# A change to a kernel

A Trainium2 kernel in raw Bass. Each change is traced through the code before it is run; then its result is given, and at the end why.

## The inputs

From the reference program:

~~~python
kernel_name = 'mk_seq_postln_d1_jaxref_r8_00a292'
~~~

The reference program's inputs, by name, type and shape:

~~~text
L0_attn_x: float32 [8, 512, 128]
L0_attn_W_in: float32 [128, 288]
L0_attn_w_conv: float32 [4, 1, 288]
L0_attn_b_conv: float32 [288]
L0_attn_theta: float32 [1, 1, 32, 4, 4]
L0_attn_decay_slopes: float32 [28]
L0_attn_anchor_slopes: float32 [4]
L0_attn_score_scale: float32 [32]
L0_attn_deriv_logits: float32 [3]
L0_attn_norm_scale: float32 [32]
L0_attn_W_re: float32 [16, 4]
L0_attn_W_im: float32 [16, 4]
L0_attn_W_out: float32 [128, 128]
L0_ffn_Wqkv: float32 [6, 128, 3072]
L0_ffn_q_scale: float32 [6, 64]
L0_ffn_k_scale: float32 [6, 64]
L0_ffn_Wo: float32 [6, 1024, 128]
L0_ffn_ln_g: float32 [6, 128]
L0_ffn_ln_b: float32 [6, 128]
L0_ffn_W1: float32 [6, 128, 682]
L0_ffn_b1: float32 [6, 682]
L0_ffn_W2: float32 [6, 341, 128]
L0_ffn_b2: float32 [6, 128]
~~~

## The kernel

This version passes the check below. Parts that the changes do not touch are left out, as marked.

~~~python
from contextlib import ExitStack
import numpy as np
import concourse.bass as bass
from concourse import mybir
F32 = mybir.dt.float32
BF16 = mybir.dt.bfloat16
F32R = mybir.dt.float32r
I32 = mybir.dt.int32
ALU = mybir.AluOpType
ACT = mybir.ActivationFunctionType
AX = mybir.AxisListType
P = 128
B, L, D = 8, 512, 128
TILES = L // P
K, H, M = 32, 4, 4
TAPS = 4
# ... lines 17 to 21 left out
DEPTH, HEADS, DH, WIN = 6, 16, 64, 32
DEPTH_RUN = DEPTH
INNER = HEADS * DH
PAIRS = HEADS // 2
HID = int(D * 4 * 2 / 3)
CHUNKS = [(c, min(P, HID - c)) for c in range(0, HID, P)]
PAD = WIN + 1
# ... lines 29 to 31 left out
def constants():
    f = np.float32
    ident = np.eye(P, dtype=f)
# ... lines 35 to 63 left out
        self.sem, self.names, self.at = sem, names, 0
# ... lines 65 to 76 left out
    def __init__(self, sem, per=1):
        self.sem, self.per = sem, per
# ... lines 79 to 88 left out
    for _ in range(3):
# ... lines 90 to 95 left out
def state_space_layer(nc, a, XT, X1T, ident):
    ORDER = [c + 4 * i for c in range(4) for i in range(2)]
    with ExitStack() as ctx:
        def sb(name, shape, dt=F32):
            return ctx.enter_context(nc.sbuf_tensor("a_" + name, shape, dt))
        def sem(name):
            return ctx.enter_context(nc.semaphore("a_" + name))
        bank = [ctx.enter_context(nc.psum_tensor(f"a_bank{i}", [P, 512], F32)) for i in range(8)]
        xin, xtok = sb("xin", [P, B, L]), sb("xtok", [P, B, TILES, D])
        w_in, w_out = sb("w_in", [P, TOTAL]), sb("w_out", [P, D])
        taps, bias = sb("taps", [P, 3, TAPS]), sb("bias", [P, 3])
        theta, logit = sb("theta", [P, P, M]), sb("logit", [P, 3])
        top, weights, total = sb("top", [P, 1]), sb("weights", [P, 3]), sb("total", [P, 1])
# ... lines 109 to 158 left out
        PROJ, VALUES, SPREAD, OUT = {2: 0, 0: 1, 1: 0}, 1, 2, 3
        CUM, MAPPED, SQUARES = [4, 5], 6, 7
# ... lines 161 to 172 left out
        def ways(engine, own, r, feat, sums, norm):
# ... lines 174 to 178 left out
            def before(steps, name, need=True):
# ... lines 180 to 203 left out
        def _(sp):
# ... lines 205 to 210 left out
        def _(dve):
# ... lines 212 to 239 left out
            dve.tensor_scalar(time_w[:, :], time_w[:, :], soft[:, 8:9], None, ALU.mult).then_inc(vector_ready, 1)
            dve.tensor_scalar(w16[:, 0:4], w16[:, 0:4], nscale[:, 0:1], None, ALU.mult)
            dve.tensor_scalar(w16[:, 4:8], w16[:, 4:8], nscale[:, 1:2], None, ALU.mult).then_inc(vector_ready, 1)
# ... lines 243 to 252 left out
            def body(r, feat, sums, norm):
                after, before, do = ways(dve, dve_s, r, feat, sums, norm)
# ... lines 255 to 341 left out
        def _(act):
# ... lines 343 to 346 left out
            act.activation(soft[:, 1:2], soft[:, 0:1], ACT.Exp, scale=-1.0).then_inc(scalar_ready, 1)
# ... lines 348 to 350 left out
            act.activation(time_w[:, :], time_w[:, :], ACT.Exp, scale=-1.0).then_inc(scalar_ready, 1)
            act.wait_ge(setup_done, 1)
            def body(r, feat, sums, norm):
                after, before, do = ways(act, act_s, r, feat, sums, norm)
# ... lines 355 to 366 left out
                def whole_turns(t):
# ... lines 368 to 370 left out
                    do(f"feat_whole{t}", lambda: act.activation(whole[:, t % 2, :], phase[:, t % 2, :], ACT.Identity, bias=magic[:, 0:1]))
                def sin_cos(t):
                    after(dve_s, f"feat_turn_abs{t}")
                    do(f"feat_sin{t}", lambda: act.activation(sin[:, t, :], turn[:, t % 2, :], ACT.Sin, scale=-TWO_PI))
                    do(f"feat_cos{t}", lambda: act.activation(cos[:, t, :], turn_abs[:, t % 2, :], ACT.Sin, scale=-TWO_PI, bias=quarter[:, 0:1]))
# ... lines 376 to 381 left out
                do("feat_values", lambda: act.activation(values[:, :, :].rearrange("p t c -> p (t c)"), bank[VALUES][:, :], ACT.Identity))
# ... lines 383 to 395 left out
                before(dve_s, f"feat_im{TILES - 1}", feat)
                do("feat_g", lambda: act.activation(g_tok[:, :, :].rearrange("p t c -> p (t c)"), bank[VALUES][:, :], ACT.Identity))
# ... lines 398 to 402 left out
                do("norm_stored", lambda: act.activation(slot(XT, r, 2)[:, PAD:], bank[OUT][:, :], ACT.Identity))
                do("norm_kept", lambda: act.activation(slot(X1T, r, 2), bank[OUT][:, :], ACT.Identity))
# ... lines 405 to 413 left out
        def _(pe):
# ... lines 415 to 420 left out
            def body(r, feat, sums, norm):
                after, before, do = ways(pe, pe_s, r, feat, sums, norm)
# ... lines 423 to 425 left out
                def cumulate(k):
# ... lines 427 to 429 left out
                    def products():
                        for t in range(TILES):
                            cols, rows = slice(P * t, P * t + P), slice(P * c, P * c + P)
                            mm = pe.matmul(bank[CUM[k % 2]][:, cols], moments[:, t, rows], late[:, 0:P], start=True, stop=(t == 0))
                            if t:
                                earlier = tiles_before[:, t - 2, rows] if t >= 2 else moments[:, 0, rows]
                                mm = pe.matmul(bank[CUM[k % 2]][:, cols], earlier, late[:, P:2 * P], start=False, stop=True)
                        return mm
# ... lines 438 to 446 left out
                def turn_tiles(name, to, source):
                    def products():
                        for t in range(TILES):
                            mm = pe.transpose(bank[to][:, P * t:P * t + P], source(t), ident[:, :])
                        return mm
                    do(name, products)
                def out_products():
                    for t in range(TILES):
                        mm = pe.matmul(bank[OUT][:, P * t:P * t + P], yg[:, P * t:P * t + P], w_out[:, :], start=True, stop=True)
                    return mm
                before(act_s, "feat_g", feat)
                before(act_s, "feat_z1", feat)
                project(0)
                project(2)
                before(act_s, "sum_num6", sums)
                before(dve_s, f"feat_im{TILES - 1}", sums)
                before(pool_s, "feat_before1", sums)
# ... lines 464 to 466 left out
                before(act_s, "sum_num7", sums)
                cumulate(1)
                before(dve_s, "sum_yg", sums)
# ... lines 470 to 477 left out
                before(act_s, "norm_kept", norm)
                do("norm_out", out_products)
                before(dve_s, "sum_ms", sums)
# ... lines 481 to 484 left out
                before(dve_s, "feat_den", feat)
# ... lines 486 to 503 left out
        def _(pool):
            pool.sem_inc(pool_s.sem, ONE)
            def body(r, feat, sums, norm):
                after, before, do = ways(pool, pool_s, r, feat, sums, norm)
# ... lines 508 to 512 left out
                def phases(t):
# ... lines 514 to 516 left out
                    else:
                        before(dve_s, f"feat_turn{t + 2}", feat)
                    do(f"feat_phase{t}", lambda: pool.tensor_tensor(
                        phase[:, t % 2, :].rearrange("p (c m) -> p c m", m=M), theta[:, :, :],
                        values[:, t, :].unsqueeze(2).to_broadcast([P, P, M]), ALU.mult))
# ... lines 522 to 534 left out
def attention_layers(nc, a, XT, ident):
    with ExitStack() as ctx:
        def sb(name, shape, dt=F32):
            return ctx.enter_context(nc.sbuf_tensor("b_" + name, shape, dt))
# ... lines 539 to 541 left out
        scores = ctx.enter_context(nc.psum_tensor("b_scores", [P, 2, 512], F32))
        turned = [ctx.enter_context(nc.psum_tensor(f"b_turned{i}", [P, 4, P], F32)) for i in range(2)]
        mix = ctx.enter_context(nc.psum_tensor("b_mix", [P, 2, 512], F32))
        wqk = sb("wqk", [P, 2 * INNER])
        w_hi, w_lo = sb("w_hi", [P, 2 * INNER], F32R), sb("w_lo", [P, 2 * INNER], F32R)
        wvT, wo = sb("wvT", [DH, HEADS, D]), sb("wo", [DH, HEADS, D])
        wvo = sb("wvo", [P, HEADS, D])
        w1_wide = 2 * HID + P - CHUNKS[-1][1]
        w1_hi, w1_lo = sb("w1_hi", [P, w1_wide], F32R), sb("w1_lo", [P, w1_wide], F32R)
        w2 = sb("w2", [P, len(CHUNKS), D])
        vectors, vec = sb("vectors", [P, DEPTH, 9]), sb("vec", [P, 9])
        B1, B1_GATE, LN_G, LN_B, B2 = 0, 3, 6, 7, 8
        rope, qk_scale = sb("rope", [P, TILES, 2, 2, DH]), sb("qk_scale", [P, 2, 2, DH])
        table = sb("table", [P, TILES, 2, 2, DH])
        mask = sb("mask", [P, 2, 512], BF16)
        ident16 = sb("ident16", [P, P], BF16)
        xs = sb("xs", [P, 2, WIN + P])
        doubled = sb("doubled", [P, 2, TILES, 2, 2 * WIN])
# ... lines 560 to 565 left out
        qT, kT = sb("qT", [P, PAIRS, P]), sb("kT", [P, 2, PAIRS, 2, WIN + P])
        top, total = sb("top", [P, HEADS]), sb("total", [P, HEADS])
        prob, probT = sb("prob", [P, HEADS, 2 * WIN]), sb("probT", [P, PAIRS, P])
        y = sb("y", [P, PAIRS, 2, P])
        xn_hi, xn_lo = sb("xn_hi", [P, L], F32R), sb("xn_lo", [P, L], F32R)
        hid = sb("hid", [P, 3, L])
        mask32 = hid[:, 0:2, :]
        xf, xn, xnT = hid[:, 0, :], hid[:, 1, :].rearrange("p (t d) -> p t d", d=D), hid[:, 2, :]
# ... lines 574 to 583 left out
        low_staged = event("low_staged")
        tokens_doubled = event("tokens_doubled")
        qk_projected = event("qk_projected", 4)
        squared = event("squared", 4)
        rotated = event("rotated", 4)
        squares_summed = event("squares_summed", 4)
        norm_step = event("norm_step", 4)
        logged, rooted = event("logged"), event("rooted")
        rope_summed, normed = event("rope_summed", 4), event("normed", 4)
# ... lines 593 to 595 left out
        top_found, subtracted = event("top_found", 2), event("subtracted", 2)
        exped = event("exped", 2)
        totalled, inverted, weighed = event("totalled", 2), event("inverted"), event("weighed", 2)
        p_turned, p_placed = event("p_turned", 2), event("p_placed", 2)
        keys_turned, keys_placed = event("keys_turned"), event("keys_placed")
        mixed, placed = event("mixed", 4), event("placed", 4)
        attn_projected, attn_added = event("attn_projected"), event("attn_added")
        f_staged, f_turned, f_copied = event("f_staged"), event("f_turned"), event("f_copied")
        f_norm_step, f_normed = event("f_norm_step", 4), event("f_normed")
        f_back, f_scaled = event("f_back"), event("f_scaled", 2)
# ... lines 606 to 609 left out
        f_out, f_added = event("f_out"), event("f_added")
        flat = lambda x: x[:, :, :].rearrange("p c t -> p (c t)")
        gate_in = [scores[:, 0, :], flat(turned[0]), scores[:, 0, :]]
        value_in = [scores[:, 1, :], flat(turned[1]), scores[:, 1, :]]
        def wait(engine, ev, rounds, part=None):
            engine.wait_ge(ev.sem, ev.value(rounds, part))
        def lags(t, prev, new):
            return new, (new or t < 1) and (prev or t >= 1), (new or t < 2) and (prev or t >= 2)
        def norm_columns(prev, t, cur, n, it):
            return slice(0 if cur else 32, 32 + TILES if prev and t == 3 else 32), n if cur else it * TILES
# ... lines 620 to 634 left out
        def at_slot(x, s):
            return XT[x, s, :] if isinstance(s, int) else XT[x, bass.ds(s, 1), :].rearrange("p o t -> p (o t)")
        b1 = a["b1"]
        fixed = [(rope[:, :, :, :, :].rearrange("p t q c d -> p (t q c d)"), a["rope"]),
                 (mask32[:, :, :].rearrange("p n c -> p (n c)"), a["mask"]),
                 (vectors[:, :, LN_G], a["ln_g"]), (vectors[:, :, LN_B], a["ln_b"]), (vectors[:, :, B2], a["b2"])]
        for c, (c0, rows) in enumerate(CHUNKS):
# ... lines 642 to 645 left out
        def _(sp):
# ... lines 647 to 650 left out
            with sp.Fori(0, DEPTH_RUN) as layer:
# ... lines 652 to 654 left out
                wait(sp, tables_made, layer - 1)
                sp.dma_start(qk_scale[:, :, :, :].rearrange("p q c d -> p (q c d)"),
                             one(a["qk_scale"]).rearrange("o p n -> p (o n)")).then_inc(scale_loaded.sem, 16)
                wait(sp, wvo_made, layer - 1)
                sp.dma_start(wvT[:, :, :], one(a["WvT"]).rearrange("o p h n -> p (o h) n")).then_inc(wvo_loaded.sem, 16)
                sp.dma_start(wo[:, :, :], one(a["Wo"]).rearrange("o (h p) n -> p (o h) n", p=DH)).then_inc(wvo_loaded.sem, 16)
                wait(sp, weights_split, layer)
                sp.dma_start(wqk[:, 0:2 * HID], one(a["W1"]).rearrange("o p n -> p (o n)")).then_inc(w1_loaded.sem, 16)
                wait(sp, f_out, layer * B - 1)
                sp.dma_start(w2[:, 0:2, :], a["W2"][bass.ds(layer, 1), 0:2 * P].rearrange("o (c p) n -> p (o c) n", p=P)).then_inc(w2_loaded.sem, 16)
# ... lines 665 to 671 stand in the diff
                dve.sem_inc(ev.sem, 2 * ev.per)
            for x in (w1_hi, w1_lo):
                dve.memset(x[:, 2 * HID:].bitcast(F32), 0.0)
            dve.memset(vectors[:, :, :], 0.0).then_inc(fixed_made.sem, 1)
            dve.memset(kT[:, 0, :, :, :].rearrange("p c n t -> p (c n t)"), 0.0)
            dve.memset(kT[:, 1, :, :, :].rearrange("p c n t -> p (c n t)"), 0.0).then_inc(fixed_made.sem, 1)
            dve.wait_ge(fixed_loaded.sem, 16 * len(fixed))
            dve.tensor_copy(ident16[:, :], ident[:, :])
            dve.tensor_copy(mask[:, :, :], mask32[:, :, :]).then_inc(fixed_made.sem, 1)
            def make_vec(layer):
                rd = layer * B - 1
                for ev in (hidden, f_scaled, gated):
                    wait(dve, ev, rd)
                src = vectors[:, layer, :] if isinstance(layer, int) else vectors[:, bass.ds(layer, 1), :].rearrange("p o c -> p (o c)")
                dve.tensor_copy(vec[:, :], src).then_inc(vec_made.sem, 1)
                wait(dve, vec_made, layer)
            def make_b2(layer):
                dve.tensor_copy(b2[:, :], vec[:, B2:B2 + 1]).then_inc(b2_made.sem, 1)
                wait(dve, b2_made, layer)
            def body(layer, it, s, before, older, first, new, ahead, following, second=False):
                prev = before is not None
                if first:
                    dve.wait_ge(qkv_loaded.sem, layer * 16 + 16)
                    wait(dve, qk_projected, it * TILES - 1)
                    for j in range(4):
                        cols = slice(512 * j, 512 * j + 512)
# ... lines 698 to 701 left out
                    wait(dve, rotated, it * TILES - 1)
                    for q in range(2):
                        for c in range(2):
                            tb = dve.tensor_tensor(table[:, :, q, c, :], rope[:, :, q, c, :],
                                                   qk_scale[:, q, c, :].unsqueeze(1).to_broadcast([P, TILES, DH]), ALU.mult)
                    tb.then_inc(tables_made.sem, 1)
                    wait(dve, tables_made, layer)
                    if not prev:
                        make_vec(layer)
                        make_b2(layer)
                for t in range(TILES):
                    cur, l1, l2 = lags(t, prev, new)
                    n = it * TILES + t
                    i = t % 2
                    def add_attention():
                        if (new or t < 3) and (prev or t >= 3):
                            wait(dve, attn_projected, n - 3)
                            at = PAD + P * ((t - 3) % TILES)
                            x = at_slot(slice(0, P), s if t >= 3 else before)[:, at:at + P]
                            dve.tensor_tensor(x, x, mix[:, 0, 0:P], ALU.add).then_inc(attn_added.sem, 1)
                    if cur:
                        wait(dve, qk_turned, n - 2)
                        for j in range(4):
                            kind = j // 2
                            wait(dve, squared, n, j)
                            heads = proj[j % 2][:, :].rearrange("p (h c d) -> p h c d", c=2, d=DH // 2)
                            cos = table[:, t, kind, 0, :].rearrange("p (c d) -> p c d", c=2).unsqueeze(1).to_broadcast([P, 8, 2, DH // 2])
                            sin = table[:, t, kind, 1, :].rearrange("p (c d) -> p c d", c=2).unsqueeze(1).to_broadcast([P, 8, 2, DH // 2])
                            dve.tensor_tensor(qk[:, i, j, :].rearrange("p (h c d) -> p h c d", c=2, d=DH // 2), heads, cos, ALU.mult)
                            wait(dve, rope_summed, n - 1, j)
                            dve.tensor_tensor(other[:, j, :].rearrange("p (h c d) -> p h c d", c=2, d=DH // 2),
                                              heads[:, :, ::-1, :], sin, ALU.mult).then_inc(rotated.sem, 1)
                            for k in (() , (0, 1), (), (2, 3))[j]:
                                dve.tensor_reduce(ss[:, 8 * k:8 * k + 8], sq[:, k, :].rearrange("p (h d) -> p h d", d=DH),
                                                  AX.X, ALU.add).then_inc(squares_summed.sem, 1)
                        wait(dve, squares_summed, n)
                    cols, round = norm_columns(prev, t, cur, n, it)
                    if prev and t == 3:
                        wait(dve, f_copied, it - 1)
                        for k in range(TILES):
                            st = dve.bn_stats(stats[:, k, :], xn[:, k, :])
# ... lines 743 to 751 left out
                    if cur or prev and t == 3:
                        x, y, h = ss[:, cols], inv[:, i, cols], half[:, cols]
                        dve.scalar_tensor_tensor(out=x, in0=x, scalar=1e-24, in1=x, op0=ALU.max, op1=ALU.max).then_inc(norm_step.sem, 1)
                    add_attention()
                    if older is not None and t == 0:
                        wait(dve, f_out, it - 2)
                        z = at_slot(slice(0, P), older)[:, PAD:]
                        dve.scalar_tensor_tensor(out=z, in0=mix[:, 1, :], scalar=b2[:, 0:1], in1=z,
# ... lines 760 to 763 left out
                    half_heads = lambda x, j: x[:, 8 * j:8 * j + 8]
                    wide = lambda x, j: half_heads(x, j).unsqueeze(2).to_broadcast([P, 8, 2 * WIN])
                    s3 = [scores[:, j, :].rearrange("p (h k) -> p h k", k=2 * WIN) for j in range(2)]
                    if l1:
                        for j in range(2):
                            wait(dve, scored, n - 1, j)
                            dve.tensor_reduce(half_heads(top, j), s3[j], AX.X, ALU.max).then_inc(top_found.sem, 1)
                    if cur or prev and t == 3:
                        wait(dve, rooted, round)
                        dve.scalar_tensor_tensor(out=h, in0=y, scalar=-0.5, in1=y, op0=ALU.mult, op1=ALU.mult).then_inc(norm_step.sem, 1)
                        wait(dve, norm_step, round, 1)
                        dve.tensor_tensor(h, h, x, ALU.mult).then_inc(norm_step.sem, 1)
                        wait(dve, norm_step, round, 2)
                        dve.scalar_tensor_tensor(out=y, in0=h, scalar=1.5, in1=y, op0=ALU.add, op1=ALU.mult).then_inc(norm_step.sem, 1)
                    if prev and t == 3:
                        wait(dve, norm_step, round, 3)
                        dve.scalar_tensor_tensor(out=shift[:, :], in0=mv[:, :, 0], scalar=-1.0, in1=inv[:, i, 32:],
                                                 op0=ALU.mult, op1=ALU.mult).then_inc(f_norm_step.sem, 1)
                    def hide(c):
                        rows = CHUNKS[c][1]
                        wait(dve, gated, it - 1, c)
                        wait(dve, f_value, it - 1, c)
                        dve.scalar_tensor_tensor(out=hid[0:rows, c, :], in0=value_in[c][0:rows], scalar=vec[0:rows, B1 + c:B1 + c + 1],
                                                 in1=hid[0:rows, c, :], op0=ALU.add, op1=ALU.mult).then_inc(hidden.sem, 1)
                    if l1:
                        for j in range(2):
                            wait(dve, top_found, n - 1, j)
                            wait(dve, p_turned, n - 2)
                            dve.tensor_tensor(half_heads(prob, j), s3[j], wide(top, j), ALU.subtract).then_inc(subtracted.sem, 1)
# ... lines 793 to 804 stand in the diff
                        for c in range(len(CHUNKS)):
                            hide(c)
                        if first:
                            make_vec(layer)
                    if first and t == 3:
                        dve.wait_ge(w1_loaded.sem, layer * 16 + 16)
                        dve.tensor_copy(w1_hi[:, 0:2 * HID], wqk[:, 0:2 * HID]).then_inc(w1_split.sem, 1)
                        wait(dve, w1_split, layer, 0)
                        dve.tensor_tensor(w1_lo[:, 0:2 * HID], wqk[:, 0:2 * HID], w1_hi[:, 0:2 * HID].bitcast(F32), ALU.subtract).then_inc(w1_split.sem, 1)
            rounds(dve, body)
        @blk.scalar
        def _(act):
            for ev in (staged, logged, rooted, squared, qk_placed, carried, exped, p_placed, keys_placed, placed, wvo_placed, f_staged, f_copied, f_normed, f_scaled, gated):
                act.sem_inc(ev.sem, 2 * ev.per)
            act.preload_act_table_set("natural_log_exp_and_others")
            wait(act, fixed_made, 0)
            def body(layer, it, s, before, older, first, new, ahead, following, second=False):
                prev = before is not None
                for t in range(TILES):
                    cur, l1, l2 = lags(t, prev, new)
                    n = it * TILES + t
                    i = t % 2
                    def stage(t, s):
                        n = it * TILES + t
                        wait(act, tokens_doubled, n - 2)
                        wait(act, low_staged, n - 2)
                        wait(act, qk_projected, n - 2)
                        for h in range(2):
                            ch = slice(DH * h, DH * h + DH)
                            at = PAD - WIN + P * (t % TILES) - h
                            cp = act.activation(xs[ch, t % 2, :], at_slot(ch, s)[:, at:at + WIN + P], ACT.Identity)
                        cp.then_inc(staged.sem, 1)
                        wait(act, staged, n, 0)
                        act.activation(x_hi[:, t % 2, :], xs[:, t % 2, WIN:], ACT.Identity).then_inc(staged.sem, 1)
                    def square(j, t):
                        n = it * TILES + t
                        wait(act, qk_projected, n, j)
                        wait(act, squares_summed, n - 1, j)
                        act.activation(sq[:, j, :], proj[j % 2][:, :], ACT.Square).then_inc(squared.sem, 1)
                    def place_qk(p):
                        o, j = (t - 1) % 2, TURNS[p]
                        wait(act, qk_turned, n - 1, p)
                        pairs = slice(4 * (j % 2), 4 * (j % 2) + 4)
                        if j < 2:
                            cp = act.activation(qT[:, pairs, :], turned[j % 2][:, :, :], ACT.Identity)
                        else:
                            for h in range(2):
                                ch = slice(DH * h, DH * h + DH)
                                cp = act.activation(kT[ch, o, pairs, h, WIN:], turned[j % 2][ch, :, :], ACT.Identity)
                        cp.then_inc(qk_placed.sem, 1)
                    def place(j):
# ... lines 856 to 859 left out
                        act.activation(y[:, :, h, WIN * w0:WIN * w0 + 2 * WIN].rearrange("p c (w q) -> p w c q", q=WIN),
                                       mix[:, h, :].rearrange("p (w c q) -> p w c q", w=2, q=WIN), ACT.Identity).then_inc(placed.sem, 1)
                    def open_gate(c):
                        rows = CHUNKS[c][1]
                        wait(act, f_gate, it - 1, c)
                        act.activation(hid[0:rows, c, :], gate_in[c][0:rows], ACT.Gelu,
                                       bias=vec[0:rows, B1_GATE + c:B1_GATE + c + 1]).then_inc(gated.sem, 1)
                    if cur and t == 0 and not ahead:
                        stage(0, s)
                        square(0, 0)
                        square(1, 0)
                    if l1:
                        place_qk(0)
                        place_qk(1)
                    if cur and t < TILES - 1:
                        stage(t + 1, s)
                    elif cur and following is not None:
                        stage(TILES, following)
# ... lines 878 to 883 stand in the diff
                    if l2:
# ... lines 885 to 897 stand in the diff
                        act.activation(log[:, cols], ss[:, cols], ACT.Ln).then_inc(logged.sem, 1)
                        wait(act, logged, round)
                        wait(act, normed, round - 2)
                        act.activation(inv[:, i, cols], log[:, cols], ACT.Exp, scale=-0.5).then_inc(rooted.sem, 1)
                    if l1:
                        o = (t - 1) % 2
                        wait(act, qk_placed, n - 1)
                        act.activation(kT[:, 1 - o, :, :, 0:WIN].rearrange("p c n t -> p (c n) t"),
                                       kT[:, o, :, :, P:].rearrange("p c n t -> p (c n) t"), ACT.Identity).then_inc(carried.sem, 1)
                    if prev and t == 3:
                        wait(act, f_norm_step, it - 1)
                        for k in range(TILES):
                            cp = act.activation(xn[:, k, :], xn[:, k, :], ACT.Identity, scale=inv[:, i, 32 + k:33 + k], bias=shift[:, k:k + 1])
                        cp.then_inc(f_normed.sem, 1)
# ... lines 912 to 941 stand in the diff
                            wait(act, wvo_made, layer, j)
                            act.activation(wvo[:, 4 * j:4 * j + 4, :], turned[j % 2][:, :, :], ACT.Identity).then_inc(wvo_placed.sem, 1)
# ... lines 944 to 950 stand in the diff
                    n, i = it * TILES + t, t % 2
# ... lines 952 to 962 stand in the diff
                        tokens = xs[:, i, WIN * w:WIN * w + 2 * WIN].unsqueeze(1).to_broadcast([P, 2, 2 * WIN])
                        cp = pool.tensor_copy(doubled[:, i, w, :, :], tokens)
                    cp.then_inc(tokens_doubled.sem, 1)
                    for j in range(4):
                        wait(pool, rotated, n, j)
                        pool.tensor_tensor(qk[:, i, j, :], qk[:, i, j, :], other[:, j, :], ALU.add).then_inc(rope_summed.sem, 1)
                        if j == 1 and (t < TILES - 1 or following is not None):
                            stage_low(t + 1)
                    wait(pool, norm_step, n)
                    for j in TURNS:
                        wait(pool, rope_summed, n, j)
# ... lines 974 to 979 stand in the diff
            for ev in (qk_projected, qk_turned, scored, p_turned, keys_turned, mixed, attn_projected, wvo_made,
                       f_turned, f_back, f_gate, f_value, f_out):
                pe.sem_inc(ev.sem, 2 * ev.per)
            wait(pe, fixed_made, 0)
            def body(layer, it, s, before, older, first, new, ahead, following, second=False):
                prev = before is not None
                for t in range(TILES):
                    cur, l1, l2 = lags(t, prev, new)
                    n = it * TILES + t
                    l3 = (new or t < 3) and (prev or t >= 3)
                    i = t % 2
                    def project(j, t):
                        n, i = it * TILES + t, t % 2
                        cols = slice(512 * j, 512 * j + 512)
                        if first and t == 0:
                            wait(pe, weights_split, layer, 2 * j + 1)
                        if j == 0:
                            wait(pe, low_staged, n)
                        if j >= 2:
                            wait(pe, rotated, n, j - 2)
                        elif j == 1:
                            wait(pe, rotated, n - 1, 3)
                        else:
                            wait(pe, rotated, n - 1, 2)
# ... lines 1004 to 1006 left out
                    def turn_qk(p):
                        j = TURNS[p]
                        wait(pe, normed, n - 1, p)
                        if p >= 2:
                            wait(pe, qk_placed, n - 1, p - 2)
                        elif p == 0:
                            wait(pe, keys_placed, n - 1)
                        elif l3:
                            wait(pe, p_placed, n - 3)
                        if p < 2 and prev and t == 0:
# ... lines 1017 to 1024 stand in the diff
                    def mix_windows(w0):
                        for w in (w0, w0 + 1):
                            for h in range(2):
                                half = slice(DH * h, DH * h + DH)
                                if w0 and w == w0:
                                    wait(pe, placed, n - 2, h)
                                mm = pe.matmul(mix[:, h, 256 * (w - w0):256 * (w - w0) + 256].rearrange("p (c q) -> p c q", q=WIN),
                                               keys[half, (t - 2) % TILES, w, :], probT[half, :, WIN * w:WIN * w + WIN],
                                               start=True, stop=True)
                                if w > w0:
                                    mm.then_inc(mixed.sem, 1)
                    def score(j):
# ... lines 1037 to 1039 left out
                        wait(pe, subtracted, n - 2, j)
                        if prev and t == 0:
# ... lines 1042 to 1044 left out
                        for c in range(4):
                            for w in range(TILES):
                                q = slice(WIN * w, WIN * w + WIN)
                                mm = pe.matmul(scores[q, j, P * c:P * c + P].rearrange("p (n k) -> p n k", n=2), qT[:, 4 * j + c, q],
                                               kT[:, (t - 1) % 2, 4 * j + c, :, WIN * w:WIN * w + 2 * WIN],
                                               start=False, stop=True, skip_group_check=True)
                        mm.then_inc(scored.sem, 1)
                    def map_heads(h, pairs=range(PAIRS)):
                        if first and t == 3:
                            wait(pe, wvo_placed, layer)
                        wait(pe, placed, n - 3, 2 + h)
                        for c in pairs:
                            mm = pe.matmul(mix[:, 0, 0:P], wvo[:, 2 * c + h, :], y[:, c, h, :],
                                           start=(h == 0 and c == 0), stop=(h == 1 and c == PAIRS - 1))
                        if h and c == PAIRS - 1:
                            mm.then_inc(attn_projected.sem, 1)
                    def feed():
                        wait(pe, w1_split, layer - 1 if first else layer)
                        wait(pe, f_scaled, it - 1, 0)
                        wait(pe, subtracted, n - 1 if l1 else it * TILES - 1)
                        for c, (c0, _) in enumerate(CHUNKS):
                            if c == 1:
                                wait(pe, f_scaled, it - 1)
                                wait(pe, keys_placed, n if new else it * TILES - 1)
# ... lines 1069 to 1071 left out
                            for out, at in ((gate_in[c], HID + c0), (value_in[c], c0)):
                                pe.matmul(out, w1_hi[:, at:at + P], xn_hi[:, :], start=True, stop=False)
                                pe.matmul(out, w1_lo[:, at:at + P], xn_hi[:, :], start=False, stop=False)
                            if c == 1:
                                wait(pe, f_low, it - 1)
                            for low in ((), (0, 1), (2,))[c]:
                                b0 = CHUNKS[low][0]
                                pe.matmul(gate_in[low], w1_hi[:, HID + b0:HID + b0 + P], xn_lo[:, :], start=False, stop=True).then_inc(f_gate.sem, 1)
                                pe.matmul(value_in[low], w1_hi[:, b0:b0 + P], xn_lo[:, :], start=False, stop=True).then_inc(f_value.sem, 1)
                    if cur and t == 0 and not ahead:
                        project(0, 0)
                        project(1, 0)
                    if l1:
                        turn_qk(0)
                        turn_qk(1)
                    if l3:
                        map_heads(0)
                    if older is not None and t == 0:
                        wait(pe, placed, n - 3 if l3 else (it - 1) * TILES - 1)
                        pe.wait_ge(w2_loaded.sem, (layer - 1 if first or second else layer) * 32 + 32)
                        for c, (c0, rows) in enumerate(CHUNKS):
# ... lines 1093 to 1098 stand in the diff
                    if l1:
                        turn_qk(2)
                        turn_qk(3)
                    if l3:
                        map_heads(1)
                    if l2:
                        for j in range(2):
                            wait(pe, weighed, n - 2, j)
                            wait(pe, qk_placed, n - 1 if l1 else n - 2, 2 + j)
                            for c in range(4):
                                pr = prob[:, 8 * j + 2 * c:8 * j + 2 * c + 2, :].rearrange("p h k -> p (h k)")
                                mm = pe.transpose(turned[j][:, c, :], pr, ident[:, :])
                            mm.then_inc(p_turned.sem, 1)
                    if l1:
                        score(0)
                        score(1)
                    if l2:
# ... lines 1116 to 1121 stand in the diff
                    if cur and (t < TILES - 1 or following is not None):
                        project(0, t + 1)
                        project(1, t + 1)
                    if cur:
                        wait(pe, tokens_doubled, n)
                        if l2:
                            wait(pe, p_placed, n - 2, 0)
                        elif l1:
                            wait(pe, qk_placed, n - 1, 2)
# ... lines 1131 to 1142 stand in the diff
                        for k in range(TILES):
                            mm = pe.transpose(turned[1][:, k, :], xn[:, k, :], ident[:, :])
                        mm.then_inc(f_back.sem, 1)
                    if l2:
                        mix_windows(2)
                    if prev and t == 3:
                        feed()
                    if first and t == 2:
                        pe.wait_ge(wvo_loaded.sem, layer * 32 + 32)
                        for j in range(4):
                            if j >= 2:
# ... lines 1154 to 1161 stand in the diff
                                mm = pe.matmul(turned[j % 2][:, c, :], wvT[:, 4 * j + c, :], wo[:, 4 * j + c, :], start=True, stop=True)
                            mm.then_inc(wvo_made.sem, 1)
            rounds(pe, body)
def final_norm(nc, a, XT, X1T, ident, out):
    with ExitStack() as ctx:
        def sb(name, shape, dt=F32):
            return ctx.enter_context(nc.sbuf_tensor("c_" + name, shape, dt))
        def sem(name):
            return ctx.enter_context(nc.semaphore("c_" + name))
        bank = [ctx.enter_context(nc.psum_tensor(f"c_bank{i}", [P, TILES, D], F32)) for i in range(2)]
        total, tok = sb("total", [P, 2, L]), sb("tok", [P, 2, TILES, D])
        stats, mv = sb("stats", [P, TILES, 6]), sb("mv", [P, TILES, 2])
        dev, eps, pause = sb("dev", [P, TILES]), sb("eps", [P, 1]), sb("pause", [P, 1])
        added, turned, deviation = sem("added"), sem("turned"), sem("deviation")
# ... lines 1176 to 1181 left out
        def _(dve):
            dve.sem_inc(steps.sem, ONE + len(steps.names))
            dve.memset(eps[:, :], LN_EPS)
            with dve.Fori(0, B // 2) as s2:
# ... lines 1186 to 1189 left out
                for q in range(2):
                    s = s2 * 2 + q
                    dve.wait_ge(turned, s + 3)
# ... lines 1193 to 1200 left out
                    for t in range(TILES):
                        step(dve.tensor_scalar(tok[:, q, t, :], bank[q][:, t, :], mv[:, t, 0:1], dev[:, t:t + 1],
                                               ALU.subtract, ALU.mult), f"norm{t}{q}", False)
        @blk.gpsimd
        def _(pool):
            pool.sem_inc(turned, 2)
            with pool.Fori(0, B // 2) as s2:
                for q in range(2):
                    s = s2 * 2 + q
                    pool.wait_ge(turned, s + 1)
                    pool.tensor_tensor(total[:, q, :], XT[:, bass.ds(s, 1), PAD:].rearrange("p o t -> p (o t)"),
                                       X1T[:, bass.ds(s, 1), :].rearrange("p o t -> p (o t)"), ALU.add).then_inc(added, 1)
        @blk.scalar
        def _(act):
            with act.Fori(0, B // 2) as s2:
                for q in range(2):
                    act.wait_ge(steps.sem, steps.count(s2 + 1, f"mean{TILES - 1}{q}"))
                    act.activation(dev[:, :], mv[:, :, 1], ACT.Sqrt, bias=eps[:, 0:1]).then_inc(deviation, 1)
        @blk.tensor
        def _(pe):
            with pe.Fori(0, B // 2) as s2:
                for q in range(2):
# ... lines 1223 to 1225 left out
                    for t in range(TILES):
                        mm = pe.transpose(bank[q][:, t, :], total[:, q, P * t:P * t + P], ident[:, :])
                    mm.then_inc(turned, 1)
        @blk.sync
        def _(sp):
# ... lines 1231 to 1239 left out
def build(nc, a, out, layers=True):
    with ExitStack() as ctx:
        XT = ctx.enter_context(nc.sbuf_tensor("XT", [P, B, SPAN], F32))
        X1T = ctx.enter_context(nc.sbuf_tensor("X1T", [P, B, L], F32))
        ident = ctx.enter_context(nc.sbuf_tensor("ident", [P, P], F32))
        state_space_layer(nc, a, XT, X1T, ident)
        if layers:
            attention_layers(nc, a, XT, ident)
        final_norm(nc, a, XT, X1T, ident, out)
def lay_out(x):
# ... lines 1250 to 1253 left out
    back = np.concatenate([qk[..., DH // 2:], qk[..., :DH // 2]], -1)
    qk = np.stack([qk, back], 2)
    W2 = g["L0_ffn_W2"]
    d = dict(
# ... lines 1258 to 1264 left out
        WvT=f(g["L0_ffn_Wqkv"][:, :, 2 * INNER:].reshape(DEPTH, D, HEADS, DH).transpose(0, 3, 2, 1)), qk_scale=f(np.broadcast_to(qk.reshape(DEPTH, 1, -1), (DEPTH, P, qk[0].size))),
# ... lines 1266 to 1269 left out
def kernel(**inputs):
# ... lines 1271 to 1276 left out
    out = nc.dram_tensor("out_dram", (B, L, D), F32, kind="ExternalOutput").ap()
# ... lines 1278 to 1280 left out
~~~

## The check

Each version is built for the chip and then run in the instruction-level simulator with its race detector on. The run must end, and the outputs must be finite and agree with the reference within bounds. A version can fail by a data race, a semaphore race, a deadlock, NaN or inf, wrong values, a read of memory that it has not written, or a refusal by the build. The simulator fills memory that was never written with NaN and refuses most reads of bytes that still belong to an earlier tile.

## Change 1, to the kernel above

~~~diff
--- before.py
+++ after.py
@@ -665,7 +665,7 @@
                 sp.dma_start(w2[0:CHUNKS[2][1], 2, :], a["W2"][bass.ds(layer, 1), 2 * P:HID].rearrange("o p n -> p (o n)")).then_inc(w2_loaded.sem, 16)
         @blk.vector
         def _(dve):
-            credit = (rotated, squares_summed, norm_step, top_found, subtracted, totalled, inverted, weighed,
+            credit = (rotated, squares_summed, norm_step, top_found, subtracted, totalled, inverted,
                       attn_added, f_norm_step, hidden, f_added, tables_made, vec_made, b2_made, fixed_made,
                       weights_split, w1_split, f_low)
             for ev in credit:
@@ -793,12 +793,12 @@
                     if l1:
                         for j in range(2):
                             wait(dve, exped, n - 1, j)
+                            if j == 0:
+                                wait(dve, weighed, n - 2)
                             dve.tensor_reduce(half_heads(total, j), half_heads(prob, j), AX.X, ALU.add).then_inc(totalled.sem, 1)
                         wait(dve, totalled, n - 1)
                         dve.reciprocal(total[:, :], total[:, :]).then_inc(inverted.sem, 1)
                         wait(dve, inverted, n - 1)
-                        for j in range(2):
-                            dve.tensor_tensor(half_heads(prob, j), half_heads(prob, j), wide(total, j), ALU.mult).then_inc(weighed.sem, 1)
                     if prev and t == 3:
                         wait(dve, f_scaled, it - 1)
                         dve.tensor_tensor(xn_lo[:, :], xnT, xn_hi[:, :].bitcast(F32), ALU.subtract).then_inc(f_low.sem, 1)
@@ -878,6 +878,9 @@
                     if cur:
                         square(2, t)
                         square(3, t)
+                    if prev and t == 3:
+                        wait(act, f_turned, it - 1)
+                        act.activation(xn[:, :, :].rearrange("p t d -> p (t d)"), mix[:, 1, :], ACT.Identity).then_inc(f_copied.sem, 1)
                     if l1:
                         place_qk(2)
                         place_qk(3)
@@ -885,13 +888,6 @@
                         for j in range(2):
                             wait(act, p_turned, n - 2, j)
                             act.activation(probT[:, 4 * j:4 * j + 4, :], turned[j][:, :, :], ACT.Identity).then_inc(p_placed.sem, 1)
-                    if prev and t == 2:
-                        wait(act, attn_added, it * TILES - 1)
-                        wait(act, f_out, it - 2)
-                        for h in range(2):
-                            ch = slice(DH * h, DH * h + DH)
-                            cp = act.activation(xf[ch, :], at_slot(ch, before)[:, PAD - h:PAD - h + L], ACT.Identity)
-                        cp.then_inc(f_staged.sem, 1)
                     if cur or prev and t == 3:
                         cols, round = norm_columns(prev, t, cur, n, it)
                         wait(act, norm_step, round, 0)
@@ -912,30 +908,42 @@
                     if l2:
                         place(0)
                         place(1)
+                    def scale_norm(x):
+                        wait(act, f_back, it - 1)
+                        act.activation(x, flat(turned[1]), ACT.Identity, scale=vec[:, LN_G:LN_G + 1],
+                                       bias=vec[:, LN_B:LN_B + 1]).then_inc(f_scaled.sem, 1)
+                    if prev and t == 3:
+                        scale_norm(xn_hi[:, :])
                     if l1:
                         for j in range(2):
                             wait(act, subtracted, n - 1, j)
                             act.activation(prob[:, 8 * j:8 * j + 8, :], prob[:, 8 * j:8 * j + 8, :], ACT.Exp).then_inc(exped.sem, 1)
-                    if cur and (t < TILES - 1 or following is not None):
+                    if cur and (t < TILES - 1 or following is not None) and not (prev and t == 3):
                         square(0, t + 1)
                         square(1, t + 1)
                     if cur:
                         wait(act, keys_turned, n)
                         act.activation(keys[:, t, :, :].rearrange("p w d -> p (w d)"), flat(turned[0]), ACT.Identity).then_inc(keys_placed.sem, 1)
-                    if prev and t == 2:
-                        wait(act, f_turned, it - 1)
-                        act.activation(xn[:, :, :].rearrange("p t d -> p (t d)"), flat(turned[1]), ACT.Identity).then_inc(f_copied.sem, 1)
                     if prev and t == 3:
-                        wait(act, f_back, it - 1)
-                        for x in (xn_hi[:, :], xnT):
-                            act.activation(x, flat(turned[1]), ACT.Identity, scale=vec[:, LN_G:LN_G + 1],
-                                           bias=vec[:, LN_B:LN_B + 1]).then_inc(f_scaled.sem, 1)
+                        scale_norm(xnT)
+                        act.preload_act_table_set("gelu_and_others")
                     if l2:
                         place(2)
                         place(3)
+                    if prev and t == 2:
+                        wait(act, attn_added, it * TILES - 1)
+                        wait(act, f_out, it - 2)
+                        for h in range(2):
+                            ch = slice(DH * h, DH * h + DH)
+                            cp = act.activation(xf[ch, :], at_slot(ch, before)[:, PAD - h:PAD - h + L], ACT.Identity)
+                        cp.then_inc(f_staged.sem, 1)
                     if prev and t == 3:
-                        for c in range(len(CHUNKS)):
-                            open_gate(c)
+                        open_gate(0)
+                        open_gate(1)
+                        if cur and following is not None:
+                            square(0, t + 1)
+                            square(1, t + 1)
+                        open_gate(2)
                         act.preload_act_table_set("natural_log_exp_and_others")
                     if first and t == 2:
                         for j in range(4):
@@ -944,7 +952,7 @@
             rounds(act, body)
         @blk.gpsimd
         def _(pool):
-            for ev in (low_staged, tokens_doubled, rope_summed, normed):
+            for ev in (low_staged, tokens_doubled, rope_summed, normed, weighed):
                 pool.sem_inc(ev.sem, 2 * ev.per)
             def body(layer, it, s, before, older, first, new, ahead, following, second=False):
                 def stage_low(t):
@@ -952,11 +960,8 @@
                     wait(pool, staged, n)
                     wait(pool, qk_projected, n - 2)
                     pool.tensor_tensor(x_lo[:, i, :], xs[:, i, WIN:], x_hi[:, i, :].bitcast(F32), ALU.subtract).then_inc(low_staged.sem, 1)
-                for t in range(TILES if new else 0):
-                    n = it * TILES + t
-                    i = t % 2
-                    if t == 0 and not ahead:
-                        stage_low(0)
+                prev = before is not None
+                def prepare(t, n, i):
                     wait(pool, keys_turned, n - 2)
                     pool.tensor_tensor(pool_pause[:, :], ident[:, 0:1], ident[:, 0:1], ALU.add)
                     for w in range(TILES):
@@ -974,6 +979,22 @@
                         x = qk[:, i, j, :].rearrange("p (h d) -> p h d", d=DH)
                         pool.tensor_tensor(x, x, inv[:, i, 8 * j:8 * j + 8].unsqueeze(2).to_broadcast([P, 8, DH]),
                                            ALU.mult).then_inc(normed.sem, 1)
+                def weigh(n):
+                    wait(pool, inverted, n - 1)
+                    for j in range(2):
+                        x = prob[:, 8 * j:8 * j + 8, :]
+                        pool.tensor_tensor(x, x, total[:, 8 * j:8 * j + 8].unsqueeze(2).to_broadcast([P, 8, 2 * WIN]),
+                                           ALU.mult).then_inc(weighed.sem, 1)
+                for t in range(TILES):
+                    cur, l1, _ = lags(t, prev, new)
+                    n = it * TILES + t
+                    i = t % 2
+                    if cur and t == 0 and not ahead:
+                        stage_low(0)
+                    if cur:
+                        prepare(t, n, i)
+                    if l1:
+                        weigh(n)
             rounds(pool, body)
         @blk.tensor
         def _(pe):
@@ -1017,8 +1038,6 @@
                             wait(pe, (gated, hidden)[p], it - 2, 1)
                         if p < 2 and first and t == 3:
                             wait(pe, wvo_placed, layer, 2 + p)
-                        if p == 1 and prev and t == 3:
-                            wait(pe, f_copied, it - 1)
                         for c in range(4):
                             mm = pe.transpose(turned[j % 2][:, c, :], qk[:, (t - 1) % 2, j, P * c:P * c + P], ident[:, :])
                         mm.then_inc(qk_turned.sem, 1)
@@ -1093,6 +1112,12 @@
                             wait(pe, hidden, it - 2, c)
                             mm = pe.matmul(mix[:, 1, :], w2[0:rows, c, :], hid[0:rows, c, :], start=(c == 0), stop=(c == 2))
                         mm.then_inc(f_out.sem, 1)
+                    if prev and t == 3:
+                        wait(pe, f_staged, it - 1)
+                        wait(pe, placed, n - 3 if l3 else it * TILES - 1)
+                        for k in range(TILES):
+                            mm = pe.transpose(mix[:, 1, P * k:P * k + P], xf[:, P * k:P * k + P], ident[:, :])
+                        mm.then_inc(f_turned.sem, 1)
                     if cur:
                         project(2, t)
                         project(3, t)
@@ -1116,6 +1141,8 @@
                         wait(pe, p_placed, n - 2)
                         wait(pe, keys_placed, n - 2)
                         wait(pe, attn_added, n - 3)
+                        if prev and t == 3:
+                            wait(pe, f_copied, it - 1)
                         if older is not None and t == 0:
                             wait(pe, f_added, it - 2)
                         mix_windows(0)
@@ -1131,12 +1158,6 @@
                         for w in range(TILES):
                             mm = pe.transpose(turned[0][:, w, :], doubled[:, i, w, :, :].rearrange("p r k -> p (r k)"), ident[:, :])
                         mm.then_inc(keys_turned.sem, 1)
-                    if prev and t == 2:
-                        wait(pe, f_staged, it - 1)
-                        wait(pe, p_placed, n - 2 if l2 else it * TILES - 1)
-                        for k in range(TILES):
-                            mm = pe.transpose(turned[1][:, k, :], xf[:, P * k:P * k + P], ident[:, :])
-                        mm.then_inc(f_turned.sem, 1)
                     if prev and t == 3:
                         wait(pe, f_normed, it - 1)
                         wait(pe, p_placed, n - 2 if l2 else it * TILES - 1)
@@ -1154,8 +1175,6 @@
                                 wait(pe, wvo_placed, layer, j - 2)
                             elif j == 0:
                                 wait(pe, keys_placed, n)
-                            elif prev:
-                                wait(pe, f_copied, it - 1)
                             else:
                                 wait(pe, p_placed, n - 2)
                             for c in range(4):
~~~

### Trace

1. Hunks in order.
 - DVE credit tuple loses `weighed`.
 - DVE softmax: adds `wait(dve, weighed, n - 2)` before the first `total` reduce and drops both multiplies of `prob`.
 - ACT t==3: copies `mix[:, 1, :]` to `xn` after square(3), raising `f_copied`.
 - ACT t==2: `xf` staging leaves its early place.
 - ACT: `scale_norm` is split into `xn_hi` before Exp and `xnT` after `keys_placed`. Gelu preload is added, staging goes after place(3), and squares of t+1 sit between open_gate(1) and open_gate(2).
 - Pool: credit for `weighed`, body recast as `prepare`, new `weigh(n)`.
 - PE: `f_copied` waits leave turn_qk(1) and the wvo loop. The xf transposes move from `turned[1]` at t==2 to `mix[:, 1]` at t==3, and an `f_copied` wait guards mix_windows(0).

2. Is `weighed` still counted correctly? Pool now does `pool.sem_inc(ev.sem, 2 * ev.per)` and two increments per `weigh`; no DVE increment remains. The waits are PE `wait(pe, weighed, n - 2, j)` and the new DVE one. For n=1 (tile 0), DVE waits for round -1, which the credit alone supplies. Single incrementing engine, one order.

3. Does every tile get a `weigh`? First body: prev False, new True, so l1 holds at t=1,2,3, giving tiles 0,1,2. Middle body: t=0..3 gives tiles 4it-1..4it+2. Tail: new False, prev True, l1 only at t=0, tile 4it-1. The old Pool loop ran zero trips in the tail; the new `for t in range(TILES)` runs them, with `prepare` and `stage_low` guarded by `cur`. PE in the tail waits on `weighed` at t=0 and t=1 for tiles 4it-2 and 4it-1. The counts match.

4. Data of `weigh`. It reads `total` after `wait(pool, inverted, n - 1)`, which follows the reciprocal. It rewrites `prob` in place; earlier accesses are Exp and the DVE reduces, ordered through `exped`, `totalled`, `inverted`. The next write of `prob` is the DVE subtract, after `wait(dve, p_turned, n - 2)`, whose transposes waited on `weighed`. The next write of `total` is held by the new wait. Operands are SBUF fp32, which GpSimd may access, and each Q7 core stays within its own partitions, so no cross-core read arises. The broadcast form matches the `normed` multiply.

5. Could Pool close a cycle by sitting in `weigh(n)`? It needs `inverted` n-1, hence `scored` n-1, hence `qk_placed` n-1, hence `normed` n-1 from the previous Pool trip. Exp on ACT is needed too. Within trip n, `tokens_doubled` n, `rope_summed` n and `low_staged` n+1 were issued before `weigh(n)`. PE at trip n needs only `weighed` n-2, from Pool trip n-1. Pool `prepare(n)` needs `norm_step` n, which rests on ACT's Ln after `p_turned` n-2; that also needs only `weighed` n-2. No cycle.

6. Does the xf transpose into `mix[:, 1]` hit live data? Take it=2, t=3, n=11. Last writer of bank 1 is mix_windows(2) at n=10, tile 8; its readers raise `placed` 8. PE does `wait(pe, placed, n - 3 ...)`, that is 8, all four parts. In the tail l3 is False and the wait is 4it-1, the last tile, placed at t=1. map_heads accumulates in `mix[:, 0]`, a different bank, so the transposes' clearing of has_written bits does not reach it.

7. Who protects bank 1 after the transposes? ACT reads it after `f_turned`; mix_windows(0) waits on `f_copied` at t==3 before writing. In the tail no l2 follows, and the next f_out waits on `hidden`, downstream of `f_copied`. During ACT's read PE may run map_heads(1) in bank 0: separate bank, no collision.

8. Are the removed waits still owed? turn_qk(1) at t=3 writes `turned[1]`; its last use is the prob transpose of n-3, with `wait(pe, p_placed, n - 3)` under l3, true as new holds; with `first`, the wvo branch waits instead in addition. The wvo j==1 case at t==2 now takes `wait(pe, p_placed, n - 2)`; l2 is true there and tile n-2's copy was the last read of `turned[1]`. Both closed.

9. Does staging at the end of ACT t=2 stall PE at t=3? Staging waits on `attn_added` 4it-1, made by DVE at t=2 from map_heads(1) of PE t=2, and on `f_out` it-2 from PE t=0. place(2), place(3) need mix_windows(2) of PE t=2. None needs PE t=3. The wvo copies come after staging, and PE's wvo j>=2 waits are reached once it finishes.

10. ACT `f_copied` position: it follows square(3,t), which needs project(3,t), which PE issues after the xf transposes. DVE's `wait(dve, f_copied, it - 1)` comes after rotations that need squares 0..3 of n, all issued. It then leads to `norm_step`, Ln, `f_norm_step`, `f_normed` in the old order.

11. Now the earliest risky wait: `scale_norm(xn_hi)` blocks ACT on `f_back` before Exp. What does PE need before f_back? mix_windows(0) needs `p_placed` n-2 and `f_copied`, both issued. project(0/1, 4) needs `rotated` n and `low_staged` n+1, from `stage(TILES, following)` earlier on ACT. keys transposes need `tokens_doubled` and `p_placed` n-2. f_back needs `f_normed`, issued. Nothing needs Exp of n-1 or the squares of n+1. `f_norm_step` on DVE precedes its `exped` wait. It clears.

12. Between the two scales, is `turned[1]` kept? PE after f_back runs mix_windows(2) and feed c==0, which use mix and scores. At c==1 it waits on full `f_scaled` and `keys_placed`. xn_hi needs part 0, which is the first increment. DVE's xn_lo waits on both parts.

13. Squares between gates: excluded from the old place by `not (prev and t == 3)` and reissued under `cur and following is not None`, so each happens once. Their PE projections precede feed. open_gate(0) and (1) need `f_low`, which needs Exp and both scales, all earlier on ACT. hide(2) waits on gated 2, after squares whose `squares_summed` n is already made. The guard lines 1069-1071 for reuse of scores at c==2 are left out; whatever gates and hides of chunk 0 they need come before the squares.

14. hid slots: open_gate(0) overwrites `xf`, (1) overwrites `xn`, (2) overwrites `xnT`. f_gate follows the PE reads, and `f_low` covers the DVE read of `xnT`. Staging writes slot 0 after `f_out` it-2.

15. Tables: after the gelu preload come Identity, Gelu and Square; Exp and Ln are before it or after the reload. The Trainium skill's ScalarE page puts cheap functions in every set; it does not list Square by name as a filler, though it groups it with identity and relu in the one-ULP class. A small residual doubt.

16. Weighing: no unordered access and no wait cycle was found. The riskiest new access is the xf transpose into `mix[:, 1]`, closed by `wait(pe, placed, n - 3 if l3 else it * TILES - 1)` before and `wait(pe, f_copied, it - 1)` after. The forecast is that the version passes.

Verdict before the run: it passes the check (chance of passing: 87 in 100).

### Result

The version passed the check. It also gave the right result on a Trainium2 chip.

## Why change 1 passed

A near version deadlocked:

~~~text
DeadlockException: Deadlock detected!
simulate(): machine quiescent with 27 timeline(s) still parked — deadlock:
  core 0 I-14522: parked on SemWait { wait: SyncWait { sync_type: semaphore, id: 152, ant_name: Some("b_placed"), wait_mode: sem_ge_imm, wait_value: Some(780), wait_reg: None }, receive_overhead_ns: 29 }
  core 0 I-14578: parked on SemWait { wait: SyncWait { sync_type: semaphore, id: 97, ant_name: Some("barrier_Pool_Activation_PE_DVE_SP_release"), wait_mode: sem_ge_imm, wait_value: Some(1), wait_reg: None }, receive_overhead_ns: 0 }
[cut]
~~~

From that version to this one:

~~~diff
--- before.py
+++ after.py
@@ -1115,5 +1115,5 @@
                     if prev and t == 3:
                         wait(pe, f_staged, it - 1)
-                        wait(pe, placed, n - 3)
+                        wait(pe, placed, n - 3 if l3 else it * TILES - 1)
                         for k in range(TILES):
                             mm = pe.transpose(mix[:, 1, P * k:P * k + P], xf[:, P * k:P * k + P], ident[:, :])
~~~

The delicate move is the `xf` transpose, now written into `mix[:, 1, ...]` at `t == 3`. That bank last held a mixed tile, which ACT reads in `place`, so PE must wait for `placed`. While new tiles arrive, tile `n - 3` is the right one. In a draining body `new` is false, so `l3 = (new or t < 3) and (prev or t >= 3)` is false at `t == 3`, and tile `n - 3` does not exist. `else it * TILES - 1` names the last real tile instead.

The near version waited on `n - 3` always. Its message shows `b_placed` parked at 780. With `DEPTH` 6, `B` 8 and `TILES` 4 there are 192 tiles, 0 to 191. `placed` has four parts a tile and a credit of 2 * 4 = 8, so its final count is 8 + 4 * 192 = 776. The value 780 is tile 192, which is `n - 3` for `it` = 48, `t` = 3, `n` = 195. No instruction makes that increment. The bodies of `value` and `rounds` are left out, but these numbers fit exactly. After the copy, `wait(pe, f_copied, it - 1)` keeps `mix_windows(0)` off the bank. The deciding rule is counting, and it comes from the code and the message.

The trace in hindsight. The forecast was right. Step 6 decided it: it took `n` = 11, found tile 8 as the bank's last user, and saw that in the tail "l3 is False and the wait is 4it-1". That is the line whose absence deadlocked the near version. Step 7 closed the other side with `f_copied`.

Step 13 left the reuse of the `scores` bank at `c == 2` to left-out lines, and step 15 left a doubt on `Square` under the gelu table set. The right result on a chip removes the doubt about the table set for this kernel. It shows no harm from the `scores` reuse, though the guard itself stays unread.

To carry over. When a buffer's use moves to another trip of a software pipeline, evaluate each new wait in the draining body too: a lagged index such as `n - 3` may name a tile past the last, whose count is never reached.
